# A change to a kernel

A Trainium2 kernel in Tile for eight cores. Each change is traced through the code before it is run; then its result is given, and at the end why.

## The inputs

From the reference program:

~~~python
kernel_name = 'mk_sandwich_d1_jaxref_r8_afd374'
~~~

The reference program's inputs, by name, type and shape, before any split over the cores:

~~~text
L0_attn_hidden: bfloat16 [8, 1024, 128]
L0_attn_w_norm_in: bfloat16 [128]
L0_attn_w_in_proj: bfloat16 [128, 1544]
L0_attn_conv_w: bfloat16 [256, 1, 4]
L0_attn_conv_b: bfloat16 [256]
L0_attn_w_dt: bfloat16 [8, 256]
L0_attn_b_dt: bfloat16 [256]
L0_attn_A_log: bfloat16 [8]
L0_attn_D: bfloat16 [8]
L0_attn_w_norm_out: bfloat16 [256]
L0_attn_w_out_proj: bfloat16 [256, 128]
L0_ffn_Wg: bfloat16 [128, 8]
L0_ffn_W1: bfloat16 [8, 128, 256]
L0_ffn_b1: bfloat16 [8, 256]
L0_ffn_W2: bfloat16 [8, 256, 128]
L0_ffn_b2: bfloat16 [8, 128]
~~~

## The kernel

This version passes the check below. Parts that the changes do not touch are left out, as marked.

~~~python
import numpy as np
import concourse.bass as bass
import concourse.tile as tile
from concourse import mybir
F32 = mybir.dt.float32
F16 = mybir.dt.float16
BF16 = mybir.dt.bfloat16
ALU = mybir.AluOpType
ACT = mybir.ActivationFunctionType
AXX = mybir.AxisListType.X
# ... lines 11 to 17 stand in the diff
class Buf:
    def __init__(self, pool):
        self.pool, self.left, self.slot = pool, 0, None
class Op:
# ... lines 22 to 34 stand in the diff
            if k in self.writer:
                deps.add(self.writer[k])
        for k in w:
            if k in self.writer:
                deps.add(self.writer[k])
            deps.update(self.readers.get(k, ()))
        for k in r:
            self.readers.setdefault(k, []).append(o)
        for k in w:
            self.writer[k] = o
            self.readers[k] = []
        o.bufs = []
        for k in (*r, *w):
            b = k[0] if isinstance(k, tuple) else k
            if isinstance(b, Buf) and b not in o.bufs:
                o.bufs.append(b)
                b.left += 1
        deps.discard(o)
        o.deps, o.succ = deps, []
        for d in deps:
            d.succ.append(o)
        self.ops.append(o)
        return o
    def run(self):
        for o in reversed(self.ops):
            o.cp = min(c for _, c, _ in o.opts) + max((s.cp + o.lat for s in o.succ), default=0.0)
        for o in self.ops:
            o.n = len(o.deps)
            o.key = o.cp + o.prio
            o.from_ = []
        ready = [o for o in self.ops if o.n == 0]
        eng, order = {}, []
        while ready:
            cand = []
            for o in ready:
                pick = None
                for e, c, fn in o.opts:
                    s = max(eng.get(e, 0.0), o.at)
# ... lines 73 to 77 left out
                for b in o.bufs:
                    if b.slot is None:
                        s = max(s, min((f[0] for f in self.free[b.pool]), default=1e9))
                cand.append((s, o, e, c, fn))
            s0, _, e0, _, _ = min(cand, key=lambda x: x[0])
# ... lines 83 to 93 left out
            order.append(o)
            for b in o.bufs:
                b.left -= 1
                if b.left == 0:
                    self.free[b.pool].append((s + c + HOP, b.slot))
            for x in o.succ:
                x.n -= 1
                x.from_.append((s + c, o.lat, e))
                if x.n == 0:
                    ready.append(x)
        assert len(order) == len(self.ops)
        self.order = order
        return max(o.start + o.cost + o.lat for o in order)
def kernel(tc, ins, outs):
    nc = tc.nc
    def full(h):
        return h[tuple(slice(None) for _ in h.shape)]
    P = lambda n: full(ins["L0_attn_" + n])
    F = lambda n: full(ins["L0_ffn_" + n])
    out = outs[0]
    V, S, G, T, D = nc.vector, nc.scalar, nc.gpsimd, nc.tensor, nc.sync
# ... lines 115 to 119 left out
    e0_np = np.zeros((128, 128))
    e0_np[0] = 1
    mk_np = -60000.0 * gt_np
    blk_np = np.zeros((128, 2, 8))
    for c in range(256):
        blk_np[c % 128, c // 128, c // 32] = 1
    sel_np = np.zeros((128, 8, 128))
    for e in range(8):
        sel_np[e, e] = 1
    cst_np = np.concatenate(
        [ident_np, tri_np, gt_np, ones_np, e0_np, mk_np, blk_np.reshape(128, 16), sel_np.reshape(128, 1024)], axis=1
    ).astype(np.float16)
    cst_d = nc.inline_tensor(cst_np)
    from contextlib import ExitStack
    with ExitStack() as es:
        cp = es.enter_context(tc.sbuf_pool(name="const", bufs=1))
        pp = es.enter_context(tc.psum_pool(name="ps", bufs=1))
# ... lines 137 to 145 stand in the diff
        def act(n, ps=True, x=0):
            return ((61 if ps else 112) + n) / 1200 + 0.093 * x
        def dve(n, m=1):
            return (66 + n / m) / 960
        def pool(n):
            return 0.1 + 0.0019 * n
        def bank(b):
            return b.slot[:]
        def bank16(b):
            return b.slot[:].bitcast(F16)
        def evict(dst, src, n, r, w, f16=False, after=(), prio=0.0):
            return op("ACT", act(n), lambda: S.copy(dst, src()), r=r, w=w, after=after, prio=prio, alt=[("DVE", dve(n, 2 if f16 else 1), lambda: V.tensor_copy(dst, src()))])
        def dma(fn, tr, r, w, prio=0.0):
            q = object()
            op("SP", 0.37, fn, r=r, w=[q], lat=0.68, prio=prio)
            op("DQ", tr, lambda: None, r=[q], w=w, lat=0.95, prio=prio)
        order_ = [1000.0]
        def load(name, shape, dt, src, tr, dst=None, w=None):
            t = c1(shape, dt, name) if dst is None else None
            o = t[:] if dst is None else dst
# ... lines 166 to 168 left out
        bias = c1([128, 256], BF16, "bias")
        op("POOL", 0.25, lambda: G.memset(bias[:], 0.0), w=["bias0"], prio=60)
        xt = c1([128, NT, 128], BF16, "xt")
        xsrc = P("hidden")[0].rearrange("(t p) d -> p t d", p=128)
        load("x0", None, None, xsrc[:, 0:4], 0.73, dst=xt[:, 0:4], w="x0")
        load("x1", None, None, xsrc[:, 4:8], 0.73, dst=xt[:, 4:8], w="x1")
        alog = load("alog", [128, 8], BF16, P("A_log").partition_broadcast(128), 0.06)
        win = load("win", [128, 1544], BF16, P("w_in_proj")[:, :], 1.17)
        nrm = load("nrm", [128, 1], BF16, P("w_norm_in").unsqueeze(1), 0.06)
        cst = load("cst", [128, 784], F16, cst_d[:, 0:784], 0.65)
        ident, tri, gt, ones, e0, mk = (cst[:, i * 128 : (i + 1) * 128] for i in range(6))
        blk = cst[:, 768:784].rearrange("p (a b) -> p a b", a=2)
# ... lines 181 to 184 left out
        dma(lambda: D.dma_start(out=bias[0:1, :], in_=P("conv_b").unsqueeze(0)), 0.02, ["bias0"], ["bias"], order_[0])
# ... lines 186 to 188 left out
        w1 = load("w1", [128, 8, 256], BF16, F("W1").rearrange("e d h -> d e h"), 1.56)
        w1r = load("w1r", [128, 8, 256], BF16, F("W1")[:, 0, :].partition_broadcast(128), 1.6)
        wg = load("wg", [128, 8], BF16, F("Wg")[:, :], 0.06)
        b2 = load("b2", [8, 128], BF16, F("b2")[:, :], 0.02)
        w2 = load("w2", [128, 16, 128], BF16, F("W2").rearrange("e (k p) d -> p (e k) d", p=128), 2.9)
        sel_t = load("sel", [8, 1024], F16, cst_d[0:8, 784:1808], 0.03)
        sel = sel_t[:].rearrange("p (a b) -> p a b", a=8)
# ... lines 196 to 198 left out
        hnT = c1([128, 3 + NT * 128], F16, "hnT")
# ... lines 200 to 204 left out
        op("DVE", 0.08, lambda: V.tensor_scalar(nrmA[:], nrmA[:], -1.0 / 32, None, ALU.mult), r=["nrmA"], w=["nrmA"])
        def pow_(dst, src, n, r, w, prio=0.0):
            return op("POOL", 0.35 + 0.16 * n, lambda: G.tensor_tensor(dst, src, nhalf[:, 0:n], ALU.pow), r=["nhalf", *r], w=w, prio=prio)
        mv = c1([128, NT, 2], F32, "mv")
        vs = c1([128, NT], F32, "vs")
        sc1 = c1([128, NT], F32, "sc1")
        nm1 = c1([128, NT], F32, "nm1")
        ve = c1([128, NT], F32, "ve")
        veE = c1([128, NT], F32, "veE")
        rve = c1([128, NT], F32, "rve")
        st6 = c1([128, NT, 6], F32, "st6")
        for g in range(2):
            sl = slice(4 * g, 4 * g + 4)
            for t in range(4 * g, 4 * g + 4):
                op("DVE", 0.22, lambda t=t: V.bn_stats(st6[:, t], xt[:, t]), r=[f"x{g}"], w=[("st6", t)], prio=20 - 20 * g)
                op("DVE", 0.1, lambda t=t: V.bn_aggr(mv[:, t], st6[:, t]), r=[("st6", t)], w=[("mv", t)], prio=20 - 20 * g)
            mvg = [("mv", t) for t in range(4 * g, 4 * g + 4)]
            op("DVE", 0.08, lambda sl=sl: V.tensor_scalar(vs[:, sl], mv[:, sl, 1], 1.0 + EPS_RMS, EPS_RMS * EPS_LN, ALU.mult, ALU.add), r=mvg, w=[("vs", g)], prio=20 - 20 * g)
            pow_(sc1[:, sl], vs[:, sl], 4, [("vs", g)], [("sc1", g)], prio=40)
            op("DVE", 0.1, lambda sl=sl: V.scalar_tensor_tensor(nm1[:, sl], mv[:, sl, 0], -1.0, sc1[:, sl], ALU.mult, ALU.mult), r=[("sc1", g), *mvg], w=[("nm1", g)])
            for t in range(4 * g, 4 * g + 4):
                op("DVE", 0.23, lambda t=t: V.tensor_scalar(hn[:, t], xt[:, t], mv[:, t, 0:1], sc1[:, t : t + 1], ALU.subtract, ALU.mult), r=[f"x{g}", ("mv", t), ("sc1", g), ("nm1", g)], w=[("hn", t)], prio=20 - 20 * g,
                   alt=[("ACT", act(128, False, 2), lambda t=t: S.activation(hn[:, t], xt[:, t], ACT.Identity, scale=sc1[:, t : t + 1], bias=nm1[:, t : t + 1]))])
        allmv = [("mv", t) for t in range(8)]
        op("DVE", 0.08, lambda: V.tensor_scalar(ve[:], mv[:, :, 1], EPS_LN, None, ALU.add), r=allmv, w=["ve"])
        op("DVE", 0.08, lambda: V.reciprocal(rve[:], ve[:]), r=["ve"], w=["rve"])
        op("DVE", 0.08, lambda: V.tensor_scalar(rve[:], rve[:], 1.0 / 256, None, ALU.mult), r=["rve"], w=["rve"])
        op("DVE", 0.08, lambda: V.tensor_scalar(veE[:], ve[:], EPS_LN, None, ALU.mult), r=["ve"], w=["veE"])
        W = c1([128, 1544], F16, "W")
        for nm, a, b in (("Wd", 1536, 1544), ("WB", 512, 1536), ("Wx", 256, 512), ("Wz", 0, 256)):
            op("DVE", dve(b - a, 4) + 0.05, lambda a=a, b=b: V.tensor_scalar(W[:, a:b], win[:, a:b], nrm[:], None, ALU.mult), r=["win", "nrm"], w=[nm])
        wx = c1([128, 4, 256], F16, "wx")
        for kk in range(4):
            op("POOL", pool(256), lambda kk=kk: G.tensor_tensor(wx[:, kk], W[:, 256:512], cw[:, :, kk], ALU.mult), r=["Wx", "cw"], w=[("wx", kk)], alt=[("DVE", dve(256), lambda kk=kk: V.tensor_tensor(wx[:, kk], W[:, 256:512], cw[:, :, kk], ALU.mult))])
        wxs = [("wx", kk) for kk in range(4)]
        wdT = c1([8, 128], F16, "wdT")
        wc = c1([128, 256], F16, "wc")
        b_ = pl.buf("one")
        op("PE", pe(128), lambda b_=b_: T.transpose(bank16(b_)[0:8, 0:128], W[:, 1536:1544], ident), r=["Wd", "cst"], w=[b_])
        evict(wdT[:], lambda b_=b_: bank16(b_)[0:8, 0:128], 128, [b_], ["wdT"], True, prio=40)
        b_ = pl.buf("one")
        op("PE", pe(256) + 0.1, lambda b_=b_: T.matmul(bank(b_)[:, 0:256], wdT[:], wdt[:], start=True, stop=True), r=["wdT", "wdt"], w=[b_])
        evict(wc[:], lambda b_=b_: bank(b_)[:, 0:256], 256, [b_], ["wc"], prio=40)
        bT = c1([128, 8, 128], F16, "bT")
        K = c1([128, 4, 2, 128], F16, "K")
        b_ = pl.buf("one")
        def f(b_=b_):
            for j in range(8):
# ... lines 253 to 265 stand in the diff
                for j in range(4):
                    T.transpose(bank16(b_)[:, 128 * j : 128 * j + 128], hn[:, 4 * g + j], ident)
            op("PE", pe(*[128] * 4), f, r=[("hn", t) for t in range(4 * g, 4 * g + 4)] + ["cst"], w=[b_])
            o = hnT[:, 3 + 512 * g : 3 + 512 * (g + 1)]
            evict(o, lambda b_=b_: bank16(b_)[:, 0:512], 512, [b_], [("hnT", g)], True)
        def hT(t, sh=0):
            return hnT[:, 3 - sh + t * 128 : 3 - sh + (t + 1) * 128]
        sp = c1([128, 2, 1024], F16, "sp")
        a16 = c1([128, NT, 8], F16, "a16")
        EWD = c1([128, 2, 3, 4, 8], F32, "EWD")
        sps_ops = []
        for g in range(2):
            for kk in range(2):
                b_ = pl.buf("one")
                op("PE", pe(512), lambda b_=b_, kk=kk, g=g: T.matmul(bank(b_), wc[:, 128 * kk : 128 * kk + 128], hnT[:, 3 + 512 * g : 515 + 512 * g], start=True, stop=True), r=["wc", ("hnT", g)], w=[b_], prio=40)
                o = op("ACT", act(512, True, 1), lambda b_=b_, kk=kk, g=g: S.activation(sp[:, kk, 512 * g : 512 * g + 512], bank(b_), ACT.Softplus, bias=bdt[:, kk : kk + 1]), r=[b_, "bdt"], w=[("sp", g, kk)], after=[dumo], prio=40)
                sps_ops.append(o)
            b_ = pl.buf("one")
            def f(b_=b_, g=g):
                for j in range(4):
                    t = 4 * g + j
                    for kk in range(2):
                        T.matmul(bank(b_)[:, 8 * j : 8 * j + 8], sp[:, kk, 128 * t : 128 * t + 128], blk[:, kk], start=(kk == 0), stop=(kk == 1))
# ... lines 289 to 327 stand in the diff
        wof = c1([128, 2, 128], F32, "wof")
        wos = c1([128, 2], F32, "wos")
        woc = c1([128, 2, 128], F16, "woc")
        for kk in range(2):
            op("DVE", 0.2, lambda kk=kk: V.tensor_scalar(wof[:, kk], wo[:, kk], nro[:, kk : kk + 1], None, ALU.mult), r=["wo", "nro"], w=[("wof", kk)])
        op("DVE", dve(256), lambda: V.tensor_reduce(wos[:], wof[:], axis=AXX, op=ALU.add), r=[("wof", 0), ("wof", 1)], w=["wos"])
        op("DVE", 0.08, lambda: V.tensor_scalar(wos[:], wos[:], 1.0 / 128, None, ALU.mult), r=["wos"], w=["wos"])
# ... lines 335 to 342 stand in the diff
        DI = c1([128, 8, 128], F16, "DI")
        op("POOL", pool(1024) - 0.1, lambda: G.tensor_tensor(DI[:], ident.unsqueeze(1).to_broadcast([128, 8, 128]), dsk[:].unsqueeze(2).to_broadcast([128, 8, 128]), ALU.mult), r=["cst", "dsk"], w=["DI"], at=14.0)
        xw = c1([128, NT, 8, 32], F16, "xw")
        Sn = c1([128, NT, 8, 32], F16, "Sn")
        Sd = c1([128, NT, 8, 32], F16, "Sd")
        t1 = c1([128, NT, 256], F16, "t1")
        yt = c1([128, NT, 256], F16, "yt")
        junk = c1([128, 256], F32, "junk")
        yT = c1([128, NT, 2, 128], F16, "yT")
        ssq = c1([128, NT], F32, "ssq")
        def xv(t):
            return zx[:, t, 256:512].rearrange("p (h q) -> p h q", h=8)
        def h8(ap):
            return ap.rearrange("p (a b) -> p a b", a=8)
        def fl(ap):
# ... lines 358 to 382 stand in the diff
                    o = bank(bs)[:, 256:512]
                    T.matmul(o, hn[:, t], fl(xw[:, t]), start=True, stop=(t == 0))
                    if t > 0:
# ... lines 386 to 399 stand in the diff
                    T.matmul(bank(by)[:, 0:256], ident, t1[:, t], start=True, stop=False)
# ... lines 401 to 407 stand in the diff
                for kk in range(2):
# ... lines 409 to 414 stand in the diff
        xnT = c1([128, NT * 128], F16, "xnT")
        osb = c1([128, NT, 128], BF16, "osb")
        sm8 = lambda name, w=1, dt=F32: c1([128, NT, w], dt, name)
        rs, q, q2, q3, q4, sm = (c1([128, NT], F32, n) for n in ("rs", "q", "q2", "q3", "q4", "sm"))
        mf = c1([128, NT, 2], F32, "mf")
        nb = c1([128, NT], F32, "nb")
# ... lines 421 to 430 stand in the diff
        last = len(GROUPS) - 1
        def post(gi, ts):
            n, t0 = len(ts), ts[0]
            sl = slice(t0, t0 + n)
            c0 = 128 * t0
            xb = xnT[:, c0 : c0 + 128 * n]
            xg = ("xc", t0 // 4)
# ... lines 438 to 448 stand in the diff
            op("DVE", 0.09, lambda: V.scalar_tensor_tensor(q2[:, sl], q[:, sl], 1.0 / 128, veE[:, sl], ALU.mult, ALU.add), r=["veE", *[("q", t) for t in ts]], w=[("q2", gi)])
            pow_(q2[:, sl], q2[:, sl], n, [("q2", gi)], [("q2", gi)])
            for t in ts:
                op("DVE", 0.22, lambda t=t: V.scalar_tensor_tensor(x1[:, t], at[:, t], q2[:, t : t + 1], xc[:, t], ALU.mult, ALU.add), r=[("at", t), ("q2", gi), xg], w=[("x1", t)])
                op("ACT", act(128, False, 1), lambda t=t: S.activation(junk[:, 0:128], x1[:, t], ACT.Square, accum_out=q3[:, t : t + 1]), r=[("x1", t)], w=[("q3", t)])
            op("DVE", 0.09, lambda: V.tensor_scalar(q3[:, sl], q3[:, sl], 1.0 / 128, EPS_LN, ALU.mult, ALU.add), r=[("q3", t) for t in ts], w=[("q3g", gi)])
# ... lines 455 to 461 stand in the diff
            def f():
                for j in range(n):
                    T.matmul(bank(bgt)[:, 8 * j : 8 * j + 8], xb[:, 128 * j : 128 * (j + 1)], wg[:], start=True, stop=True)
            op("PE", pe(*[8] * n), f, r=[("xnT", gi), "wg"], w=[bgt])
            lg = lambda: bank(bgt)[:, 0 : 8 * n].rearrange("p (a b) -> p a b", a=n)
            for j, t in enumerate(ts):
# ... lines 468 to 474 stand in the diff
            op("DVE", 0.08, lambda: V.reciprocal(sm[:, sl], sm[:, sl]), r=[("sm", gi)], w=[("sm", gi)])
            op("DVE", 0.1, lambda: V.tensor_tensor(s16[:, sl], ms[:, sl], sm[:, sl].unsqueeze(2).to_broadcast([128, n, 8]), ALU.mult), r=[("ms", gi), ("sm", gi)], w=[("s16", gi)])
            bst = pl.buf("one")
            def f():
                for j, t in enumerate(ts):
                    T.transpose(bank16(bst)[0:8, 128 * j : 128 * j + 128], s16[:, t], ident)
            op("PE", pe(*[128] * n), f, r=[("s16", gi)], w=[bst])
            evict(sT[:, c0 : c0 + 128 * n], lambda: bank16(bst)[0:8, 0 : 128 * n], 128 * n, [bst], [("sT", gi)], True)
# ... lines 483 to 554 stand in the diff
                op("DVE", 0.08, lambda t=t: V.bn_aggr(mf[:, t], st6[:, t]), r=[("st6", t)], w=[("mf", t)])
            mfs = [("mf", t) for t in ts]
            op("DVE", 0.07, lambda: V.tensor_scalar(q4[:, sl], mf[:, sl, 1], EPS_LN, None, ALU.add), r=mfs, w=[("q4g", gi)])
            pow_(q4[:, sl], q4[:, sl], n, [("q4g", gi)], [("q4g", gi)])
            op("DVE", 0.07, lambda: V.tensor_tensor(nb[:, sl], mf[:, sl, 0], q4[:, sl], ALU.mult), r=[*mfs, ("q4g", gi)], w=[("nb", gi)])
            op("DVE", 0.07, lambda: V.tensor_tensor(nb[:, sl], mv[:, sl, 0], nb[:, sl], ALU.subtract), r=allmv, w=[("nb", gi)])
            for j, t in enumerate(ts):
                op("ACT", act(128, False, 1), lambda t=t: S.activation(x1[:, t], x1[:, t], ACT.Identity, bias=nb[:, t : t + 1]), r=[("nb", gi)], w=[("x1", t)],
                   alt=[("POOL", 0.6, lambda t=t: G.tensor_scalar(x1[:, t], x1[:, t], nb[:, t : t + 1], None, ALU.add))])
                op("DVE", 0.26, lambda j=j, t=t: V.scalar_tensor_tensor(osb[:, t], bank(bf)[:, 128 * j : 128 * (j + 1)], q4[:, t : t + 1], x1[:, t], ALU.mult, ALU.add), r=[bf, ("q4g", gi), ("x1", t)], w=[("osb", t)])
            def f():
                ev = every[gi][:]
                inc = cc.remote_dma_broadcast_einops(ev, fl(osb[:, sl]), remote_sem=cc.sems[gi], repeat="R p f -> S p R f")
                cc.wait_inc(cc.sems[gi], inc, acquire=[ev])
            qk = object()
            op("POOL", 0.1, f, r=[("osb", t) for t in ts], w=[qk], lat=0.7)
            op("DQ", 0.73 * n, lambda: None, r=[qk], w=[("ev", gi)], lat=1.2)
# ... lines 572 to 578 stand in the diff
        with tc.manual_schedule():
            pl.run()
~~~

## The check

Each version is built for the chip and then run in the instruction-level simulator with its race detector on. The run must end, and the outputs must be finite and agree with the reference within bounds. A version can fail by a data race, a semaphore race, a deadlock, NaN or inf, wrong values, a read of memory that it has not written, or a refusal by the build. The simulator fills memory that was never written with NaN and refuses most reads of bytes that still belong to an earlier tile. Tile gives a tile its slot at its first write; tiles of one tag take their slots in the order in which the code first writes them, while other ready work may be reordered; a deadlock over slots is found when the kernel is built. The race detector takes semaphore waits and drains, with what follows from them, as order. Queue order serves between TensorE's matmuls and transposes, except in the row-tile case below; on another engine it does not order a compute instruction's write after an earlier compute instruction's read, whatever the distance. It also counts as data races, when nothing orders them, two engines on one PSUM bank and 32-partition quadrant, reads included; two matmuls from different row tiles of one tiling mode into one bank and quadrant; and two Pool instructions in which different Q7 cores both read or both write the same 16 partitions, the cores being counted from each operand's start partition. A wait on an engine's compute instruction covers its earlier compute instructions. Most reads of SBUF or PSUM bytes last written under another tensor's name are refused, padding included.

## Change 1, to the kernel above

~~~diff
--- before.py
+++ after.py
@@ -11,7 +11,10 @@
 EPS_RMS = float(np.finfo(np.float32).eps)
 EPS_LN = 1e-5
 NT = 8
-GROUPS = ((0, 1, 2, 3), (4, 5), (6, 7))
+GROUPS = ((0, 1), (2, 3), (4, 5), (6, 7))
+NF = 2
+SCAN_W = 0.5
+FFN_W = 2.0
 HOP = 0.12
 def input_shard_spec():
     return {"L0_attn_hidden": (("core_a", "core_b", "hbm"), None, None)}
@@ -22,13 +25,13 @@
     pass
 class Plan:
     def __init__(self, pools):
-        self.ops, self.writer, self.readers = [], {}, {}
+        self.ops, self.writer, self.readers, self.base = [], {}, {}, 0.0
         self.free = {k: [(0.0, t) for t in v] for k, v in pools.items()}
     def buf(self, pool):
         return Buf(pool)
     def op(self, eng, cost, fn, r=(), w=(), after=(), lat=HOP, prio=0.0, at=0.0, alt=()):
         o = Op()
-        o.i, o.lat, o.prio, o.at = len(self.ops), lat, prio, at
+        o.i, o.lat, o.prio, o.at = len(self.ops), lat, prio + self.base, at
         o.opts = [(eng, cost, fn), *alt]
         deps = set(after)
         for k in r:
@@ -137,9 +140,8 @@
         dp = es.enter_context(tc.tile_pool(name="dr", bufs=1, space=bass.MemoryType.DRAM))
         def c1(shape, dt, name):
             return cp.tile(shape, dt, name=name)
-        bigs = [pp.tile([128, 2, 512], F32, name=f"big{i}") for i in range(2)]
-        onesb = [pp.tile([128, 512], F32, name=f"one{i}") for i in range(4)]
-        pl = Plan({"big": bigs, "one": onesb})
+        banks = [pp.tile([128, 512], F32, name=f"bank{i}") for i in range(8)]
+        pl = Plan({"one": banks[: 8 - NF], "f": banks[8 - NF :]})
         op = pl.op
         def pe(*cols):
             return sum(max(0.03, 0.0005 * c) for c in cols)
@@ -253,13 +255,14 @@
                 T.transpose(bank16(b_)[:, 128 * j : 128 * j + 128], W[:, 512 + 128 * j : 640 + 128 * j], ident)
         op("PE", pe(*[128] * 8), f, r=["WB", "cst"], w=[b_])
         evict(bT[:].rearrange("p a b -> p (a b)"), lambda b_=b_: bank16(b_), 1024, [b_], ["bT"], True)
-        b_ = pl.buf("big")
-        def f(b_=b_):
-            for h in range(8):
-                r = slice(64 * (h % 2), 64 * (h % 2) + 64)
-                T.matmul(b_.slot[:, h % 2, 128 * (h // 2) : 128 * (h // 2 + 1)], bT[r, 4 + h // 2], bT[r, h // 2], start=True, stop=True)
-        op("PE", pe(*[128] * 8) + 0.8, f, r=["bT"], w=[b_])
-        evict(K[:].rearrange("p a b c -> p b a c"), lambda b_=b_: b_.slot[:].rearrange("p b (a c) -> p b a c", a=4), 1024, [b_], ["K"])
+        for j in range(2):
+            b_ = pl.buf("one")
+            def f(b_=b_, j=j):
+                r = slice(64 * j, 64 * j + 64)
+                for i in range(4):
+                    T.matmul(bank(b_)[:, 128 * i : 128 * i + 128], bT[r, 4 + i], bT[r, i], start=True, stop=True)
+            op("PE", pe(*[128] * 4) + 0.15, f, r=["bT"], w=[b_])
+            evict(K[:, :, j, :], lambda b_=b_: bank(b_).rearrange("p (a c) -> p a c", a=4), 512, [b_], [("K", j)])
         for g in range(2):
             b_ = pl.buf("one")
             def f(b_=b_, g=g):
@@ -289,39 +292,32 @@
             op("PE", pe(*[1] * 8), f, r=[("sp", g, 0), ("sp", g, 1), "cst"], w=[b_], prio=40)
             op("DVE", 0.12, lambda b_=b_, g=g: V.tensor_tensor(a16[:, 4 * g : 4 * g + 4], bank(b_)[:, 0:32].rearrange("p (a b) -> p a b", a=4), nrmA[:].unsqueeze(1).to_broadcast([128, 4, 8]), ALU.mult), r=[b_, "nrmA"], w=[("a16", g)], prio=40)
         zx = c1([128, NT, 512], F16, "zx")
-        silu_ops = []
-        for g in range(4):
-            b_ = pl.buf("big")
-            for j in range(2):
-                def f(b_=b_, j=j, g=g):
-                    t = 2 * g + j
-                    o = b_.slot[:, j, 256:512]
-                    T.matmul(b_.slot[:, j, 0:256], hT(t), W[:, 0:256], start=True, stop=True)
-                    T.matmul(o, e0, bias[:], start=True, stop=False)
-                    for kk in range(4):
-                        T.matmul(o, hT(t, 3 - kk), wx[:, kk], start=False, stop=(kk == 3))
-                t = 2 * g + j
-                op("PE", pe(*[256] * 6), f, r=["Wz", "bias", "cst", "hnTpad", *wxs, ("hnT", 0)] + ([("hnT", 1)] if t >= 4 else []), w=[(b_, j)])
-            o = op("ACT", act(1024) + (1.28 if g == 0 else 0), lambda b_=b_, g=g: S.activation(zx[:, 2 * g : 2 * g + 2].rearrange("p a b -> p (a b)"), b_.slot[:].rearrange("p a b -> p (a b)"), ACT.Silu), r=[(b_, 0), (b_, 1)], w=[("zx", g)], after=sps_ops)
-            silu_ops.append(o)
-        for g in range(2):
+        silu_ops, exps = [], []
+        zx_mm = {}
+        def zxs(t):
+            b_ = pl.buf("one")
+            def f():
+                o = bank(b_)[:, 256:512]
+                T.matmul(bank(b_)[:, 0:256], hT(t), W[:, 0:256], start=True, stop=True)
+                T.matmul(o, e0, bias[:], start=True, stop=False)
+                for kk in range(4):
+                    T.matmul(o, hT(t, 3 - kk), wx[:, kk], start=False, stop=(kk == 3))
+            zx_mm[t] = op("PE", pe(*[256] * 6), f, r=["Wz", "bias", "cst", "hnTpad", *wxs, ("hnT", 0)] + ([("hnT", 1)] if t >= 4 else []), w=[b_])
+            silu_ops.append(op("ACT", act(512) + (1.28 if t % 4 == 0 else 0), lambda: S.activation(zx[:, t], bank(b_), ACT.Silu), r=[b_], w=[("zx", t)], after=sps_ops + (exps if t >= 4 else [])))
+        def ewds(g):
             b_ = pl.buf("one")
             def f(b_=b_, g=g):
                 a_fl = a16[:, 4 * g : 4 * g + 4].rearrange("p a b -> p (a b)")
                 for i, m in enumerate((tri, gt, ones)):
                     T.matmul(bank(b_)[:, 32 * i : 32 * i + 32], m, a_fl, start=True, stop=True)
             op("PE", pe(*[32] * 3) + 0.1, f, r=[("a16", g), "cst"], w=[b_])
-            op("ACT", act(96) + (1.28 if g == 0 else 0), lambda b_=b_, g=g: S.activation(EWD[:, g].rearrange("p a b c -> p (a b c)"), bank(b_)[:, 0:96], ACT.Exp), r=[b_], w=[("EWD", g)], after=silu_ops)
+            op("ACT", act(96) + 1.28, lambda b_=b_, g=g: S.activation(EWD[:, g].rearrange("p a b c -> p (a b c)"), bank(b_)[:, 0:96], ACT.Exp), r=[b_], w=[("EWD", g)], after=silu_ops[: 4 * g + 4])
         U = c1([128, 8, NT * 128], F16, "U")
-        for g in range(2):
-            for hp in range(4):
-                b_ = pl.buf("big")
-                def f(b_=b_, hp=hp, g=g):
-                    for j in range(2):
-                        T.matmul(b_.slot[:, j, :], K[:, hp, j], hnT[:, 3 + 512 * g : 3 + 512 * (g + 1)], start=True, stop=True)
-                op("PE", pe(512, 512), f, r=["K", ("hnT", g)], w=[b_])
-                o = U[:, 2 * hp : 2 * hp + 2, 512 * g : 512 * (g + 1)]
-                evict(o, lambda b_=b_: b_.slot[:], 1024, [b_], [("U", g, hp)])
+        def us(g):
+            for h in range(8):
+                b_ = pl.buf("one")
+                op("PE", pe(512), lambda b_=b_, h=h: T.matmul(bank(b_), K[:, h // 2, h % 2], hnT[:, 3 + 512 * g : 3 + 512 * (g + 1)], start=True, stop=True), r=[("K", h % 2), ("hnT", g)], w=[b_])
+                evict(U[:, h, 512 * g : 512 * (g + 1)], lambda b_=b_: bank(b_), 512, [b_], [("U", g, h)])
         xc = c1([128, NT, 128], F32, "xc")
         for g in range(2):
             op("POOL", pool(512), lambda g=g: G.tensor_tensor(xc[:, 4 * g : 4 * g + 4], xt[:, 4 * g : 4 * g + 4], mv[:, 4 * g : 4 * g + 4, 0:1].to_broadcast([128, 4, 128]), ALU.subtract), r=[f"x{g}", *[("mv", t) for t in range(4 * g, 4 * g + 4)]], w=[("xc", g)], at=16.0)
@@ -335,8 +331,10 @@
         for kk in range(2):
             op("DVE", 0.2, lambda kk=kk: V.tensor_scalar(woc[:, kk], wof[:, kk], wos[:, kk : kk + 1], None, ALU.subtract), r=["wos", ("wof", kk)], w=[("woc", kk)])
         w1c = c1([128, 8, 256], F16, "w1c")
-        op("DVE", dve(2048, 2), lambda: V.tensor_tensor(w1c[:], w1[:], w1r[:], ALU.subtract), r=["w1", "w1r"], w=["w1c"], at=16.0)
-        op("POOL", 0.55, lambda: G.dma_start(out=w1c[0:1], in_=F("b1").unsqueeze(0)), w=["w1c"], lat=2.5)
+        for i in range(4):
+            op("POOL", pool(512), lambda i=i: G.tensor_tensor(w1c[:, 2 * i : 2 * i + 2], w1[:, 2 * i : 2 * i + 2], w1r[:, 2 * i : 2 * i + 2], ALU.subtract), r=["w1", "w1r"], w=[("w1c", i)], at=14.0,
+               alt=[("DVE", dve(512, 2), lambda i=i: V.tensor_tensor(w1c[:, 2 * i : 2 * i + 2], w1[:, 2 * i : 2 * i + 2], w1r[:, 2 * i : 2 * i + 2], ALU.subtract))])
+        op("POOL", 0.55, lambda: G.dma_start(out=w1c[0:1], in_=F("b1").unsqueeze(0)), r=[("w1c", i) for i in range(4)], w=["w1c"], lat=2.5)
         Rt = c1([128, 4, 8, 128], F16, "Rt")
         Mt = c1([128, 4, 8, 128], F16, "Mt")
         MGt = c1([128, 4, 8, 128], F16, "MGt")
@@ -358,25 +356,36 @@
             return ap.rearrange("p a b -> p (a b)")
         def ewd(i, t):
             return EWD[:, t // 4, i, t % 4].unsqueeze(2).to_broadcast([128, 8, 32])
+        mgs = []
         for t in range(NT):
             g = t // 4
-            zk = ("zx", t // 2)
-            uk = [("U", g, hp) for hp in range(4)]
+            if t % 4 == 0:
+                pl.base = SCAN_W * (NT - 1 - t)
+                us(g)
+                for i in range(4):
+                    zxs(t + i)
+                ewds(g)
+            pl.base = SCAN_W * (NT - 1 - t)
+            zk = ("zx", t)
+            uk = [("U", g, h) for h in range(8)]
             op("POOL", pool(1024) - 0.1, lambda t=t: G.tensor_tensor(Rt[:, t % 4], tri.unsqueeze(1).to_broadcast([128, 8, 128]), a16[:, t].unsqueeze(2).to_broadcast([128, 8, 128]), ALU.mult), r=["cst", ("a16", g)], w=[("R", t % 4)], prio=10)
-            bd = pl.buf("big")
-            def f(t=t, bd=bd):
-                for j in range(2):
-                    T.matmul(bd.slot[:, j, :].rearrange("p (a b) -> p a b", a=4), ident, mk.unsqueeze(1).to_broadcast([128, 4, 128]), start=True, stop=False)
-                    T.matmul(bd.slot[:, j, :], gt, fl(Rt[:, t % 4, 4 * j : 4 * j + 4]), start=False, stop=True)
-            dop = op("PE", pe(512, 512, 512, 512), f, r=[("R", t % 4), "cst"], w=[bd])
-            op("ACT", act(1024), lambda t=t, bd=bd: S.activation(fl(Mt[:, t % 4]), fl(bd.slot[:]), ACT.Exp), r=[bd], w=[("M", t % 4)], after=silu_ops)
-            bg = pl.buf("big")
-            def f(t=t, bg=bg):
-                for j in range(2):
-                    T.matmul(bg.slot[:, j, :].rearrange("p (a b) -> p a b", a=4), hT(t), U[:, 4 * j : 4 * j + 4, t * 128 : (t + 1) * 128], start=True, stop=True)
-            op("PE", pe(512, 512), f, r=[("hnT", g), *uk], w=[bg], after=[dop])
-            mg = op("DVE", dve(1024), lambda t=t, bg=bg: V.tensor_tensor(fl(MGt[:, t % 4]), fl(bg.slot[:]), fl(Mt[:, t % 4]), ALU.mult), r=[bg, ("M", t % 4)], w=[("MG", t % 4)])
-            bs = pl.buf("one")
+            for j in range(2):
+                bd = pl.buf("one")
+                def f(t=t, bd=bd, j=j):
+                    T.matmul(bank(bd).rearrange("p (a b) -> p a b", a=4), ident, mk.unsqueeze(1).to_broadcast([128, 4, 128]), start=True, stop=False)
+                    T.matmul(bank(bd), gt, fl(Rt[:, t % 4, 4 * j : 4 * j + 4]), start=False, stop=True)
+                dop = op("PE", pe(512, 512), f, r=[("R", t % 4), "cst"], w=[bd], after=[zx_mm[4 * g + 3], *mgs[-6:-5]])
+                o = op("ACT", act(512), lambda t=t, bd=bd, j=j: S.activation(fl(Mt[:, t % 4, 4 * j : 4 * j + 4]), bank(bd), ACT.Exp), r=[bd], w=[("M", t % 4, j)], after=silu_ops)
+                if t < 4:
+                    exps.append(o)
+                bg = pl.buf("one")
+                def f(t=t, bg=bg, j=j):
+                    T.matmul(bank(bg).rearrange("p (a b) -> p a b", a=4), hT(t), U[:, 4 * j : 4 * j + 4, t * 128 : (t + 1) * 128], start=True, stop=True)
+                op("PE", pe(512), f, r=[("hnT", g), *uk[4 * j : 4 * j + 4]], w=[bg], after=[dop])
+                mgs.append(op("DVE", dve(512), lambda t=t, bg=bg, j=j: V.tensor_tensor(fl(MGt[:, t % 4, 4 * j : 4 * j + 4]), bank(bg), fl(Mt[:, t % 4, 4 * j : 4 * j + 4]), ALU.mult), r=[bg, ("M", t % 4, j)], w=[("MG", t % 4, j)]))
+            if 0 < t < NT - 1:
+                op("DVE", dve(256), lambda t=t, bs=bs: V.tensor_tensor(Sd[:, t], h8(bank(bs)[:, 256:512]), ewd(2, t), ALU.mult), r=[(bs, 1), ("EWD", g)], w=[("Sd", t)])
+            bs, bi = pl.buf("one"), pl.buf("one")
             if t < NT - 1:
                 op("POOL", pool(256), lambda t=t: G.tensor_tensor(xw[:, t], xv(t), ewd(1, t), ALU.mult), r=[zk, ("EWD", g)], w=[("xw", t)])
                 def f(t=t, bs=bs):
@@ -386,14 +395,12 @@
                         T.matmul(o, ident, fl(Sd[:, t]), start=False, stop=True)
                 op("PE", pe(256, 256), f, r=[("hn", t), ("xw", t)] + ([("Sd", t)] if t else []), w=[(bs, 1)])
                 evict(fl(Sn[:, t + 1]), lambda bs=bs: bank(bs)[:, 256:512], 256, [(bs, 1)], [("Sn", t + 1)])
-                if t < NT - 2:
-                    op("DVE", dve(256), lambda t=t, bs=bs: V.tensor_tensor(Sd[:, t + 1], h8(bank(bs)[:, 256:512]), ewd(2, t + 1), ALU.mult), r=[(bs, 1), ("EWD", (t + 1) // 4)], w=[("Sd", t + 1)])
             if t > 0:
-                def f(t=t, bs=bs):
+                def f(t=t, bi=bi):
                     for h in range(8):
-                        T.matmul(bank(bs)[:, 32 * h : 32 * h + 32], U[:, h, t * 128 : (t + 1) * 128], Sn[:, t, h], start=True, stop=True)
-                op("PE", pe(*[32] * 8), f, r=[("Sn", t), *uk], w=[(bs, 0)])
-                op("DVE", dve(256), lambda t=t, bs=bs: V.tensor_tensor(h8(t1[:, t]), h8(bank(bs)[:, 0:256]), ewd(0, t), ALU.mult), r=[(bs, 0), ("EWD", g)], w=[("t1", t)])
+                        T.matmul(bank(bi)[:, 32 * h : 32 * h + 32], U[:, h, t * 128 : (t + 1) * 128], Sn[:, t, h], start=True, stop=True)
+                op("PE", pe(*[32] * 8), f, r=[("Sn", t), *uk], w=[bi])
+                op("DVE", dve(256), lambda t=t, bi=bi: V.tensor_tensor(h8(t1[:, t]), h8(bank(bi)[:, 0:256]), ewd(0, t), ALU.mult), r=[bi, ("EWD", g)], w=[("t1", t)])
             by = pl.buf("one")
             def f(t=t, by=by):
                 if t > 0:
@@ -401,7 +408,7 @@
                 for h in range(8):
                     T.matmul(bank(by)[:, 32 * h : 32 * h + 32], DI[:, h], xv(t)[:, h], start=(t == 0), stop=False)
                     T.matmul(bank(by)[:, 32 * h : 32 * h + 32], MGt[:, t % 4, h], xv(t)[:, h], start=False, stop=(t == 0 or h == 7))
-            op("PE", pe(256, *[32] * 16), f, r=["DI", ("MG", t % 4), zk] + ([("t1", t)] if t else []), w=[by])
+            op("PE", pe(256, *[32] * 16), f, r=["DI", ("MG", t % 4, 0), ("MG", t % 4, 1), zk] + ([("t1", t)] if t else []), w=[by])
             op("DVE", dve(256), lambda t=t, by=by: V.tensor_tensor(yt[:, t], bank(by)[:, 0:256], zx[:, t, 0:256], ALU.mult), r=[by, zk], w=[("y", t)])
             op("ACT", act(256, False, 1), lambda t=t: S.activation(junk[:], yt[:, t], ACT.Square, accum_out=ssq[:, t : t + 1]), r=[("y", t)], w=[("ssq", t)])
             def f(t=t, by=by):
@@ -409,6 +416,7 @@
                     T.transpose(bank16(by)[:, 512 + 128 * kk : 640 + 128 * kk], yt[:, t, 128 * kk : 128 * (kk + 1)], ident)
             op("PE", pe(128, 128), f, r=[("y", t)], w=[(by, 1)])
             evict(fl(yT[:, t]), lambda by=by: bank16(by)[:, 512:768], 256, [(by, 1), by], [("yT", t)], True)
+        pl.base = 0.0
         x1 = c1([128, NT, 128], F32, "x1")
         at = c1([128, NT, 128], F32, "at")
         xn = c1([128, NT, 128], F16, "xn")
@@ -421,10 +429,9 @@
         mx, ex, ms = (c1([128, NT, 8], F32, n) for n in ("mx", "ex", "ms"))
         s16 = c1([128, NT, 8], F16, "s16")
         sT = c1([8, NT * 128], F16, "sT")
-        sB = c1([128, 8, 512], F16, "sB")
-        sB1 = c1([128, 8, 256], F16, "sB1")
-        xs = c1([128, 6, 512], F16, "xs")
-        hs = c1([128, 6, 1024], F16, "hs")
+        sBs = [c1([128, 8, 128 * len(ts)], F16, f"sB{i}") for i, ts in enumerate(GROUPS[:-1])]
+        xs = c1([128, 6, 2, 256], F16, "xs")
+        hs = c1([128, 8, 512], F16, "hs")
         nxs = [0]
         nhs = [0]
         every = [c1([128, 8, 128 * len(ts)], BF16, f"every{i}") for i, ts in enumerate(GROUPS)]
@@ -438,11 +445,11 @@
             op("DVE", 0.09, lambda: V.scalar_tensor_tensor(rs[:, sl], ssq[:, sl], 256 * EPS_RMS, rve[:, sl], ALU.add, ALU.mult), r=["rve", *[("ssq", t) for t in ts]], w=[("rs", gi)])
             pow_(rs[:, sl], rs[:, sl], n, [("rs", gi)], [("rs", gi)])
             bo = pl.buf("one")
-            for j, t in enumerate(ts):
-                def f(j=j, t=t):
+            def f():
+                for j, t in enumerate(ts):
                     for kk in range(2):
                         T.matmul(bank(bo)[:, 128 * j : 128 * (j + 1)], yT[:, t, kk], woc[:, kk], start=(kk == 0), stop=(kk == 1))
-                op("PE", pe(128, 128), f, r=[("yT", t), ("woc", 0), ("woc", 1)], w=[(bo, j)])
+            op("PE", pe(*[128] * 2 * n), f, r=[*[("yT", t) for t in ts], ("woc", 0), ("woc", 1)], w=[(bo, j) for j in range(n)])
             for j, t in enumerate(ts):
                 op("DVE", 0.26, lambda j=j, t=t: V.scalar_tensor_tensor(at[:, t], bank(bo)[:, 128 * j : 128 * (j + 1)], rs[:, t : t + 1], xc[:, t], ALU.mult, ALU.add), r=[(bo, j), ("rs", gi), xg], w=[("at", t)])
                 op("ACT", act(128, False, 1), lambda t=t: S.activation(junk[:, 0:128], at[:, t], ACT.Square, accum_out=q[:, t : t + 1]), r=[("at", t)], w=[("q", t)])
@@ -455,7 +462,8 @@
             pow_(q3[:, sl], q3[:, sl], n, [("q3g", gi)], [("q3g", gi)])
             bx = pl.buf("one")
             for j, t in enumerate(ts):
-                op("DVE", 0.18, lambda t=t: V.tensor_scalar(xn[:, t], x1[:, t], q3[:, t : t + 1], None, ALU.mult), r=[("x1", t), ("q3g", gi)], w=[("xn", t)])
+                op("DVE", 0.2, lambda t=t: V.tensor_scalar(xn[:, t], x1[:, t], q3[:, t : t + 1], None, ALU.mult), r=[("x1", t), ("q3g", gi)], w=[("xn", t)],
+                   alt=[("ACT", act(128, False, 1), lambda t=t: S.activation(xn[:, t], x1[:, t], ACT.Copy, scale=q3[:, t : t + 1])), ("POOL", 0.6, lambda t=t: G.tensor_scalar(xn[:, t], x1[:, t], q3[:, t : t + 1], None, ALU.mult))])
                 op("PE", pe(128), lambda j=j, t=t: T.transpose(bank16(bx)[:, 128 * j : 128 * j + 128], xn[:, t], ident), r=[("xn", t)], w=[(bx, j)])
             evict(xb, lambda: bank16(bx)[:, 0 : 128 * n], 128 * n, [(bx, j) for j in range(n)], [("xnT", gi)], True)
             bgt = pl.buf("one")
@@ -468,7 +476,7 @@
                 op("DVE", 0.1, lambda j=j, t=t: V.max(mx[:, t], bank(bgt)[:, 8 * j : 8 * j + 8]), r=[bgt], w=[("mx", t)])
             mxs = [("mx", t) for t in ts]
             op("DVE", 0.11, lambda: V.tensor_tensor(ex[:, sl], lg(), mx[:, sl, 0:1].to_broadcast([128, n, 8]), ALU.subtract), r=[bgt, *mxs], w=[("ex", gi)])
-            op("ACT", act(8 * n, False), lambda: S.activation(ex[:, sl], ex[:, sl], ACT.Exp), r=[("ex", gi)], w=[("ex", gi)])
+            op("ACT", act(8 * n, False), lambda: S.activation(ex[:, sl], ex[:, sl], ACT.Exp), r=[("ex", gi)], w=[("ex", gi)], after=silu_ops)
             op("DVE", 0.11, lambda: V.tensor_tensor(ms[:, sl], lg(), mx[:, sl, 1:2].to_broadcast([128, n, 8]), ALU.is_ge), r=[bgt, *mxs], w=[("ms", gi)])
             op("DVE", 0.1, lambda: V.tensor_tensor(ms[:, sl], ms[:, sl], ex[:, sl], ALU.mult), r=[("ms", gi), ("ex", gi)], w=[("ms", gi)])
             op("DVE", 0.1, lambda: V.tensor_reduce(sm[:, sl], ms[:, sl], axis=AXX, op=ALU.add), r=[("ms", gi)], w=[("sm", gi)])
@@ -483,72 +491,57 @@
             op("POOL", 0.15, lambda: G.memset(xb[0:1, :], 1.0), r=[], w=[("xnT", gi)])
             if gi < last:
                 sd = dp.tile([8, 128 * n], F16, name=f"sd{gi}")
-                dst = sB if gi == 0 else sB1
+                dst = sBs[gi]
                 dma(lambda: D.dma_start(out=sd[:], in_=sT[:, c0 : c0 + 128 * n]), 0.05, [("sT", gi)], [("sd", gi)])
                 dma(lambda: D.dma_start(out=dst[:], in_=sd[:, :].partition_broadcast(128)), 0.8 * n, [("sd", gi)], [("sB", gi)])
+        lastw = []
         def ffn(gi, ts):
             n, t0 = len(ts), ts[0]
-            fp = 3.0 * (last - gi)
+            fp = FFN_W * (last - gi)
             w = 128 * n
             c0 = 128 * t0
             xb = xnT[:, c0 : c0 + w]
-            bf = pl.buf("one")
+            bf = pl.buf("f")
             fst = [None]
             def f():
                 for j in range(n):
                     T.matmul(bank(bf)[:, 128 * j : 128 * (j + 1)], sT[:, c0 + 128 * j : c0 + 128 * j + 128], b2[:], start=(j == 0), stop=False, skip_group_check=True)
-            op("PE", pe(*[128] * n) + 0.1, f, r=[("sT", gi), "b2"], w=[bf])
-            step = 1 if n == 4 else 2
-            for e in range(0, 8, step):
-                on_act = (e // step) % 4 != 3
-                es_ = list(range(e, e + step))
+            op("PE", pe(*[128] * n) + 0.1, f, r=[("sT", gi), "b2"], w=[bf], after=lastw[-1:])
+            for e in range(0, 8, 2):
+                scaled = gi == last or e < 6
                 xk = nxs[0] % 6
-                hk = nhs[0] % 6
-                nhs[0] += 1
+                if scaled:
+                    nxs[0] += 1
+                    xo, xi = xs[:, xk, :, 0:w], xb.unsqueeze(1).to_broadcast([128, 2, w])
                 if gi == last:
-                    if e % 4 == 0:
-                        bb = pl.buf("big")
-                        def f(e=e, bb=bb):
-                            for i in range(4):
-                                T.matmul(fl(bb.slot[:])[:, w * i : w * (i + 1)], sel[:, e + i], sT[:, c0 : c0 + w], start=True, stop=True)
-                        op("PE", pe(*[w] * 4) + 0.1, f, r=[("sT", gi), "cst"], w=[bb])
-                    nxs[0] += 1
-                    op("DVE", dve(512), lambda e=e, bb=bb, xk=xk: V.tensor_tensor(xs[:, xk].rearrange("p (a b) -> p a b", a=2), xb.unsqueeze(1).to_broadcast([128, 2, w]), fl(bb.slot[:])[:, w * (e % 4) : w * (e % 4 + 2)].rearrange("p (a b) -> p a b", a=2), ALU.mult), r=[bb, ("xnT", gi)], w=[("xs", xk)], prio=fp)
-                    scaled = True
-                elif on_act:
-                    nxs[0] += 1
-                    dst = sB if gi == 0 else sB1
-                    xargs = (xs[:, xk].rearrange("p (a b) -> p a b", a=step), xb.unsqueeze(1).to_broadcast([128, step, w]), dst[:, e : e + step], ALU.mult)
-                    op("DVE", dve(512, 2), lambda a=xargs: V.tensor_tensor(*a), r=[("sB", gi), ("xnT", gi)], w=[("xs", xk)], prio=fp, alt=[("POOL", pool(512), lambda a=xargs: G.tensor_tensor(*a))])
-                    scaled = True
-                else:
-                    scaled = False
-                bh = pl.buf("big")
-                def f(e=e, bh=bh, xk=xk, scaled=scaled):
-                    for i in range(step):
+                    bb = pl.buf("one")
+                    def f(e=e, bb=bb):
+                        for i in range(2):
+                            T.matmul(bank(bb)[:, w * i : w * (i + 1)], sel[:, e + i], sT[:, c0 : c0 + w], start=True, stop=True)
+                    op("PE", pe(w, w) + 0.05, f, r=[("sT", gi), "sel"], w=[bb], prio=fp)
+                    op("DVE", dve(2 * w), lambda bb=bb, xo=xo, xi=xi: V.tensor_tensor(xo, xi, bank(bb)[:, 0 : 2 * w].rearrange("p (a b) -> p a b", a=2), ALU.mult), r=[bb, ("xnT", gi)], w=[("xs", xk)], prio=fp)
+                elif scaled:
+                    a_ = (xo, xi, sBs[gi][:, e : e + 2], ALU.mult)
+                    op("DVE", dve(2 * w, 2), lambda a_=a_: V.tensor_tensor(*a_), r=[("sB", gi), ("xnT", gi)], w=[("xs", xk)], prio=fp, alt=[("POOL", pool(2 * w), lambda a_=a_: G.tensor_tensor(*a_))])
+                for i in range(2):
+                    hk = nhs[0] % 8
+                    nhs[0] += 1
+                    bh = pl.buf("one")
+                    def f(e=e, i=i, bh=bh, xk=xk, scaled=scaled):
                         for kk in range(2):
-                            rhs = xs[:, xk, w * i : w * (i + 1)] if scaled else xb
-                            T.matmul(fl(bh.slot[:])[:, w * (step * kk + i) : w * (step * kk + i + 1)], w1c[:, e + i, 128 * kk : 128 * (kk + 1)], rhs, start=True, stop=True)
-                op("PE", pe(*[w] * 2 * step), f, r=["w1c", *([("xs", xk)] if scaled else [("xnT", gi), ("sB", gi)])], w=[bh], prio=fp)
-                if on_act:
-                    op("ACT", act(1024), lambda bh=bh, hk=hk: S.activation(hs[:, hk], fl(bh.slot[:]), ACT.Relu), r=[bh], w=[("hs", hk)], prio=fp)
-                elif scaled:
-                    op("DVE", dve(1024), lambda bh=bh, hk=hk: V.tensor_scalar(hs[:, hk], fl(bh.slot[:]), 0.0, None, ALU.max), r=[bh], w=[("hs", hk)], prio=fp)
-                else:
-                    dst = sB if gi == 0 else sB1
-                    def f(bh=bh, hk=hk, e=e, dst=dst):
-                        o = hs[:, hk].rearrange("p (k c) -> p k c", k=2)
-                        i0 = fl(bh.slot[:]).rearrange("p (k c) -> p k c", k=2)
-                        i1 = fl(dst[:, e : e + step]).unsqueeze(1).to_broadcast([128, 2, step * w])
-                        V.scalar_tensor_tensor(o, i0, 0.0, i1, ALU.max, ALU.mult)
-                    op("DVE", dve(1024), f, r=[bh, ("sB", gi)], w=[("hs", hk)], prio=fp)
-                def f(e=e, hk=hk):
-                    for i in range(step):
+                            rhs = xs[:, xk, i, 0:w] if scaled else xb
+                            T.matmul(bank(bh)[:, w * kk : w * kk + w], w1c[:, e + i, 128 * kk : 128 * (kk + 1)], rhs, start=True, stop=True)
+                    op("PE", pe(w, w), f, r=["w1c", *([("xs", xk)] if scaled else [("xnT", gi), ("sB", gi)])], w=[bh], prio=fp)
+                    if scaled:
+                        op("ACT", act(2 * w), lambda bh=bh, hk=hk: S.activation(hs[:, hk, 0 : 2 * w], bank(bh)[:, 0 : 2 * w], ACT.Relu), r=[bh], w=[("hs", hk)], prio=fp, alt=[("DVE", dve(2 * w), lambda bh=bh, hk=hk: V.tensor_scalar(hs[:, hk, 0 : 2 * w], bank(bh)[:, 0 : 2 * w], 0.0, None, ALU.max))])
+                    else:
+                        op("DVE", dve(2 * w), lambda bh=bh, hk=hk, e=e, i=i: V.scalar_tensor_tensor(hs[:, hk, 0 : 2 * w].rearrange("p (k c) -> p k c", k=2), bank(bh)[:, 0 : 2 * w].rearrange("p (k c) -> p k c", k=2), 0.0, sBs[gi][:, e + i].unsqueeze(1).to_broadcast([128, 2, w]), ALU.max, ALU.mult), r=[bh, ("sB", gi)], w=[("hs", hk)], prio=fp)
+                    def f(e=e, i=i, hk=hk):
                         for kk in range(2):
                             for j in range(n):
-                                c = w * (step * kk + i) + 128 * j
+                                c = w * kk + 128 * j
                                 T.matmul(bank(bf)[:, 128 * j : 128 * (j + 1)], hs[:, hk, c : c + 128], w2[:, 2 * (e + i) + kk], start=False, stop=(e + i == 7 and kk == 1), skip_group_check=True)
-                op("PE", pe(*[128] * 2 * step * n), f, r=[("hs", hk), "w2"], w=[bf], prio=fp)
+                    lastw.append(op("PE", pe(*[128] * 2 * n), f, r=[("hs", hk), "w2"], w=[bf], prio=fp))
             sl = slice(t0, t0 + n)
             for j, t in enumerate(ts):
                 op("DVE", 0.21, lambda j=j, t=t: V.bn_stats(st6[:, t], bank(bf)[:, 128 * j : 128 * (j + 1)]), r=[bf], w=[("st6", t)])
@@ -572,7 +565,9 @@
             for j in range(n):
                 dma(lambda j=j: D.dma_start(out=out[:, c0 + 128 * j : c0 + 128 * j + 128, :].rearrange("r p d -> p r d"), in_=every[gi][:, :, 128 * j : 128 * j + 128]), 1.46, [("ev", gi)], [("out", gi, j)])
         for gi, ts in enumerate(GROUPS):
+            pl.base = SCAN_W * (NT - 1 - ts[-1])
             post(gi, ts)
+        pl.base = 0.0
         for gi, ts in enumerate(GROUPS):
             ffn(gi, ts)
         cc = es.enter_context(tc.collective(replica_groups=[list(range(8))], shared_outs=[ev[:] for ev in every], sems=len(GROUPS)))
~~~

### Trace

1. Hunks in order.
- Constants: `GROUPS` becomes four pairs; `NF = 2` and two weights are new.
- `Plan`: `base` is added to each op's priority.
- PSUM: two two-bank `big` tiles and four `one` tiles become eight `bank{i}`, six in pool `one` and two in pool `f`.
- `K`: two half products, keys `("K", j)`.
- `zx`, `EWD`, `U`: one bank per step, inside `zxs`, `ewds`, `us`.
- `w1c`: four pieces on POOL or DVE, then the b1 DMA.
- Scan: `bd`, `bg` per half; `bs` split into `bs` and `bi`; `Sd` moves to the next trip.
- Post: one `bo` op, alternatives for `xn`, an `after` on the softmax Exp.
- FFN: `bf` from pool `f`, one expert per hidden bank, `xs` [128,6,2,256], `hs` [128,8,512], three `sBs`.

2. PSUM space. Eight tiles of 512 fp32 are 2048 bytes each, one bank each, 16 KiB in all, which is the whole of PSUM. The old layout was 2×2+4 = 8 banks. It fits exactly.

3. SBUF growth. Old `sB`+`sB1` are 8192+4096 = 12288 bytes; the three `sBs` are 3×4096 = 12288. `xs` stays 6144. `hs` falls from 12288 to 8192. `every` stays at 16384 in total. No growth.

4. `K`. Trip j=0 uses rows 0–63, j=1 rows 64–127, each into its own Buf. Could the two row tiles meet in one bank? Both Bufs are separate; the second can receive the same bank only after the eviction that takes `left` to 0, and Tile orders that reuse through the eviction read. Index check: old h = 2i+j went to `K[:, i, j]`; the new copy writes `K[:, :, j, :]` from column block i. `us` reads `K[:, h // 2, h % 2]` under key `("K", h % 2)`. Same bytes, same key.

5. `zxs`. `T.matmul(bank(b_)[:, 0:256], ..., stop=True)` finishes before the bias matmul with `start=True` clears the bank's bits. The Trainium skill says that a start clears bits and not data, so columns 0–255 survive. The four shifted matmuls then add on columns 256–511. Silu reads all 512 columns, all written. The names `t` and `b_` are function locals, so deferred lambdas bind correctly.

6. Ordering by `after`. `exps` holds 8 ops when `zxs(4)` runs (t=0..3, two halves); `silu_ops` holds 4 at t<4 and 8 later. `ewds(1)` waits on `silu_ops[:8]`. `deps = set(after)` copies at creation, and each op refers only to older ones, so the graph has no cycle.

7. `mgs[-6:-5]`. With lengths 0 to 5 the slice is empty; with length 6 it gives index 0; with length 8 (t=4, j=0) index 2. The list is thus well formed.

8. Can the planner run out of the six `one` banks? The worst holders are `zxs(4..7)`, four banks waiting on `exps`, and `ewds(1)`, one bank waiting on the silus. One bank remains. The early scan needs it for `bd` (freed by Exp, whose silus 0–3 are done) and then `bg` (freed by the MG multiply, whose M half exists): both advance with a single bank. The risk is `dop` 8 (t=4) taking that last bank before `dop` 7. It waits for mg 2 and for `R` slot 0's earlier reader, and its `base` is lower (0.5·3 against 0.5·4), while the t=3 ops also have the silus and the rest of the scan behind them in `cp`. The choice itself is in left-out lines 83 to 93, so this is made unlikely rather than excluded.

9. `Sd` and the moved `bs`. At t=1 the `Sd` op captures `bs` by default argument before `bs, bi = pl.buf(...)` rebinds it, so it reads the bank of t=0, key `(bs, 1)`. It writes `Sd[:,1]` using `ewd(2, 1)`, and the matmul of t=1 reads it later in the list. At t=4 `ewds(1)` has already been listed. At t=6 `Sd[:,6]` comes from bank t=5; at t=7 none is written and none is read. The unused `bs` at t=7 and `bi` at t=0 own no ops and so take no bank.

10. Rings. `M` and `MG` keys carry (t%4, j); the `by` op reads both MG halves. `R` is read by both `dop`s, and its next writer, four trips later, picks up both readers through `self.readers`. U keys: `uk[4j:4j+4]` covers the four heads of `bg`; `bi` reads all eight.

11. `w1c`. Four POOL/DVE pieces cover experts 0–7. The b1 DMA reads all four keys and writes `"w1c"`, which is what FFN matmuls read. Is row 0 of a piece overwritten after b1? No: the DMA depends on all pieces. The POOL operands all start at partition 0, so each Q7 core keeps its own partitions.

12. Post with n=2. `bo` uses 256 columns and writes keys `(bo,0)`, `(bo,1)`. `xg` is t0//4 = 0,0,1,1. The `xn` alternatives: ACT Copy with a per-partition `scale`, and POOL `tensor_scalar` on SBUF only, legal since `x1` and `q3` are SBUF. The Trainium skill has scale as an immediate or a [128,1] pointer, which covers the ACT form.

13. FFN for gi=0, w=256. e=0,2,4 are scaled, `xk` 0,1,2; e=6 is not and reads `xb`. Hidden columns are 0–511, one bank. `hk` runs 0..7, then wraps; keys `("hs", hk)` order reuse. For e=6 the DVE op gives max(h,0)·s; scaled gives relu(s·h), equal for s≥0. Last group: `bb` fills 2·256 = 512 columns and reads key `"sel"`, matching the load's name.

14. `bf`. The b2 op starts with j=0 clearing the bank, j=1 overwriting clear bits; all later matmuls carry `start=False`, and key `bf` chains them in expert order, so `stop` at e+i==7 is last. Could another start clear it? Pool `f` is separate from `one`, so no other tensor shares the bank while it is open. Group 2 needs group 0's bank freed, which needs only group 0's tail.

15. Communication. `sems=len(GROUPS)` gives four, one per group and per `every` tile; each wait uses `cc.sems[gi]`, so no increment serves two waits.

16. Weighing. No race, stale read or wrong index appears. The riskiest new access is the `Sd` read of the earlier `bs`, closed by `bs=bs` standing before the rebinding. What remains is bank exhaustion in the planner, with its selection lines unprinted. The forecast is a pass.

Verdict before the run: it passes the check (chance of passing: 81 in 100).

### Result

The version passed the check.

## Why change 1 passed

A near version read memory that it had not written, or went out of bounds:

~~~text
concourse.bass_interp.WorkerFailure: Worker process crashed during simulation: 1 (exit code 1), 2 (exit code 1), 3 (exit code 1), 4 (exit code 1), 5 (exit code 1), 6 (exit code 1), 7 (exit code 1), 8 (exit code 1)
Worker 1 raised RuntimeError: Attempt to read data for sbuf tensor EWD_150 (id: 45) accessed memory that's uninitialized
(The other workers' errors are in this exception's `raised`, and on stderr.)
~~~

From that version to this one:

~~~diff
--- before.py
+++ after.py
@@ -384,4 +384,6 @@
                 op("PE", pe(512), f, r=[("hnT", g), *uk[4 * j : 4 * j + 4]], w=[bg], after=[dop])
                 mgs.append(op("DVE", dve(512), lambda t=t, bg=bg, j=j: V.tensor_tensor(fl(MGt[:, t % 4, 4 * j : 4 * j + 4]), bank(bg), fl(Mt[:, t % 4, 4 * j : 4 * j + 4]), ALU.mult), r=[bg, ("M", t % 4, j)], w=[("MG", t % 4, j)]))
+            if 0 < t < NT - 1:
+                op("DVE", dve(256), lambda t=t, bs=bs: V.tensor_tensor(Sd[:, t], h8(bank(bs)[:, 256:512]), ewd(2, t), ALU.mult), r=[(bs, 1), ("EWD", g)], w=[("Sd", t)])
             bs, bi = pl.buf("one"), pl.buf("one")
             if t < NT - 1:
@@ -394,6 +396,4 @@
                 op("PE", pe(256, 256), f, r=[("hn", t), ("xw", t)] + ([("Sd", t)] if t else []), w=[(bs, 1)])
                 evict(fl(Sn[:, t + 1]), lambda bs=bs: bank(bs)[:, 256:512], 256, [(bs, 1)], [("Sn", t + 1)])
-                if t < NT - 2:
-                    op("DVE", dve(256), lambda t=t, bs=bs: V.tensor_tensor(Sd[:, t + 1], h8(bank(bs)[:, 256:512]), ewd(2, t + 1), ALU.mult), r=[(bs, 1), ("EWD", (t + 1) // 4)], w=[("Sd", t + 1)])
             if t > 0:
                 def f(t=t, bi=bi):
~~~

For a read, `Plan.op` adds a dependency only where the key is already in `self.writer`, so a reader listed before its writer gets no edge to it. The writer, listed later, finds that reader in `self.readers` and is made to wait for it. That rule comes from the code. The easiest place to break it is `Sd`, because change 1 moves the `EWD` ops into the scan: `ewds(g)` is now called only when `t % 4 == 0`.

The near version lists the decay in the trip before its use, with `ewd(2, t + 1)` and key `("EWD", (t + 1) // 4)`. At t=3 that is `("EWD", 1)`, whose only writer, `ewds(1)`, is listed in trip 4. The op therefore gets no edge to that writer, and the Exp in `ewds(1)` gets an edge to the op, so every order of the planner places the read first. The message, a read of uninitialized `EWD_150`, fits this. It names only the tensor, but every other printed read of `EWD` is listed after its writer, and the two versions differ only in this op.

In the passing version the op stands in trip t under `if 0 < t < NT - 1:`, after `ewds(g)`, and reads `ewd(2, t)` with `("EWD", g)`. At t=4 the writer is already listed. It also stands before `bs, bi = pl.buf("one"), pl.buf("one")`, so `bs=bs` still takes the previous trip's bank. In the kernel before change 1 the early form was safe because both `EWD` groups were listed ahead of the scan.

On a chip. No chip run of this version is shown, and a pass in the simulator leaves that open.

The trace in hindsight. The forecast was right. Step 9 decided it with "At t=4 `ewds(1)` has already been listed". Step 16 then gave `bs=bs` as the closing line, although the near version's fault lay in the `EWD` order.

Step 8 is false in "One bank remains". The t=3 `bs` can also be held, since its `Sd` reader at t=4 waits for `EWD` 1, which waits for silus 4 to 7, which wait for all eight `exps`. That makes 4 + 1 + 1 = 6 of the six `one` banks, leaving none while a t=3 Exp may still need one. The pass shows that the planner found an order avoiding this. Step 8 also rested on the left-out selection lines.

To carry over. When a planner takes dependencies from keys already written in list order, and a producer is moved into the loop that consumes it, run each look-ahead read such as `t + 1` at the group boundary and check that its writer is listed first.
